# A change to a kernel

A Trainium2 kernel in Tile. Each change is traced through the code before it is run; then its result is given, and at the end why.

## The inputs

From the reference program:

~~~python
kernel_name = 'mk_gnn_resnorm_d1_gnn_r16_466f2a'
~~~

The reference program's inputs, by name, type and shape:

~~~text
x: float32 [3125, 128]
src: int32 [100000]
dst: int32 [100000]
edge_type_5: int32 [100000]
L0_gnn_W_Q: float32 [5, 8, 128, 16]
L0_gnn_W_K: float32 [5, 8, 128, 16]
L0_gnn_W_V: float32 [5, 8, 128, 16]
L0_gnn_attn_bias: float32 [5, 8]
L0_gnn_out_proj_w: float32 [128, 128]
L0_gnn_out_proj_b: float32 [128]
L0_gnn_ln_gamma: float32 [128]
L0_gnn_ln_beta: float32 [128]
~~~

## The kernel

This version passes the check below. Parts that the changes do not touch are left out, as marked.

~~~python
from contextlib import ExitStack
import concourse.bass as bass
import concourse.tile as tile
from concourse import mybir
from concourse._compat import with_exitstack
from concourse.masks import make_identity
F32 = mybir.dt.float32
BF16 = mybir.dt.bfloat16
I32 = mybir.dt.int32
AF = mybir.ActivationFunctionType
ALU = mybir.AluOpType
AX = mybir.AxisListType
PSUM = bass.MemoryType.PSUM
DRAM = bass.MemoryType.DRAM
P = 128
N = 3125
NT = 25
NP = NT * P
R = 5
HEADS = 8
HD = 16
H = 128
E = 100000
C = 782
# ... lines 25 to 27 left out
KVW = 2 * H
SW = H + 2 * HEADS
J = 34
# ... lines 31 to 34 left out
GE = 512
T = GE // P
NGR = -(-E // GE)
HG = 99
HR = NGR - HG
G3 = 3
STEPS = [G3] * ((NGR - 4) // G3) + [2, 2]
NST = len(STEPS)
G0 = [sum(STEPS[:k]) for k in range(NST + 1)]
AT = [(k, i) for k in range(NST) for i in range(STEPS[k])]
WN = 25
WR = WN * R
RH = 3
QN = 8
QR = QN * R
NTILE = -(-E // P)
LANES = R * HEADS
L3 = G3 * LANES
SEG = 64
WIDE = GE + 2 * SEG
MW = WIDE + 1
# ... lines 56 to 64 stand in the diff
    ctx: ExitStack,
    tc: tile.TileContext,
    x: bass.AP,
    src: bass.AP,
    dst: bass.AP,
    edge_type: bass.AP,
    w_q: bass.AP,
    w_k: bass.AP,
    w_v: bass.AP,
    attn_bias: bass.AP,
    out_w: bass.AP,
    out_b: bass.AP,
    gamma: bass.AP,
    beta: bass.AP,
    out: bass.AP,
):
    nc = tc.nc
    flag = ctx.enter_context(tc.tile_pool(name="flag", bufs=1))
# ... lines 83 to 93 left out
assert G0[-1] == NGR
# ... lines 95 to 98 left out
def full_at(b):
    last = P * E // N * (b + 1) + slack(b + 1)
    return -(-min(E, last) // GE) - 1 if b < NT - 1 else NGR - 1
def tiles_of(g):
    return -(-min(GE, E - g * GE) // P)
def block_of(g):
    return min(
        b for b in range(NT)
        if b == NT - 1 or P * E // N * (b + 1) - slack(b + 1) >= min(E, (g + 1) * GE)
    )
def windowed_path(
    tc, n_bad_i, x, src, dst, edge_type, w_q, w_k, w_v, attn_bias, out_w, out_b, gamma, beta, out
):
    nc = tc.nc
    ctx = ExitStack()
    const = ctx.enter_context(tc.tile_pool(name="const", bufs=1))
    dram = ctx.enter_context(tc.tile_pool(name="dram", bufs=1, space=DRAM))
    kv_d = dram.tile([((NT - 1) * P + 64) * R, KVW], F32, name="kv_d")
    q_d = dram.tile([NP * R * 3, H], BF16, name="q_d")
    key_d = dram.tile([NGR, GE], BF16, name="key_d")
    msk_d = dram.tile([NGR, MW], BF16, name="msk_d")
    def keep(name, shape, dt=F32):
        return const.tile(shape, dt, name=name)
# ... lines 122 to 128 stand in the diff
    out_wT = keep("out_wT", [P, H])
    gamma_t = keep("gamma_t", [P, H])
    beta_t = keep("beta_t", [P, H])
# ... lines 132 to 141 stand in the diff
    pps = pre.enter_context(tc.tile_pool(name="pps", bufs=1, space=PSUM))
    work = pre.enter_context(tc.tile_pool(name="work", bufs=2))
    ident = keep("ident", [P, P])
    make_identity(nc, ident)
    full = (NT - 1) * P
    xn = keep("xn", [P, NT, H])
    nc.vector.memset(xn[:, NT - 1, :], 0.0)
    fr = load.tile([1, NGR * T], I32, name="fr")
    nc.vector.memset(fr[:, NTILE:], 0)
    wn = load.tile([2 * R * HEADS, H * HD], F32, name="wn")
    wnq = load.tile([R * HEADS, H * HD], F32, name="wnq")
    def load_x(c0, c1):
        nc.sync.dma_start(
            xn[:, c0:c1, :], x[c0 * P : c1 * P].rearrange("(i p) h -> p i h", p=P)
        )
    for s, a in enumerate((w_k, w_v)):
# ... lines 158 to 161 left out
    with nc.allow_non_contiguous_dma(reason="one element of each group"):
        nc.sync.dma_start(
            fr[:, : NTILE - 1],
            dst[: (NTILE - 1) * P].rearrange("(o g i) -> o g i", o=1, i=P)[:, :, 0],
        )
        nc.sync.dma_start(
            fr[:, NTILE - 1 : NTILE],
            dst[(NTILE - 1) * P : (NTILE - 1) * P + 1].rearrange("(o g) -> o g", o=1),
        )
    load_x(4, 10)
    def load_rows(name, a, pad):
        t = load.tile([HG, 2, GE], I32, name=name)
        nc.vector.memset(t[:, 1, :], pad)
        nc.sync.dma_start(t[:, 0, :], a[: HG * GE].rearrange("(g i) -> g i", i=GE))
        nc.sync.dma_start(
            t[: HR - 1, 1, :], a[HG * GE : (NGR - 1) * GE].rearrange("(g i) -> g i", i=GE)
        )
        rest = E - (NGR - 1) * GE
        nc.gpsimd.dma_start(
            t[HR - 1 : HR, 1, :rest], a[(NGR - 1) * GE :].rearrange("(g i) -> g i", g=1)
        )
        return t
    mid = SEG + 1
    dst_w = load.tile([HG, 2, mid + GE + SEG], I32, name="dst_w")
    nc.vector.memset(dst_w[:, 1, :], FAR)
    nc.vector.memset(dst_w[:, 0, :mid], -1)
    def rows_of(first, n):
        return bass.AP(
            tensor=dst.tensor, offset=dst.offset + first * GE - mid, ap=[[GE, n], [1, mid + GE + SEG]]
        )
    nc.sync.dma_start(dst_w[1:HG, 0, :], rows_of(1, HG - 1))
    nc.sync.dma_start(dst_w[: HR - 1, 1, :], rows_of(HG, HR - 1))
# ... lines 194 to 196 left out
    rest = E - (NGR - 1) * GE
# ... lines 198 to 251 left out
        (nc.scalar.copy if b in (1, 3) else nc.vector.tensor_copy)(xT, tp)
# ... lines 253 to 340 left out
        for n, (c0, c1) in enumerate(((0, 4), (4, 8), (8, 10))):
# ... lines 342 to 355 left out
    near = load.tile([HG, 2, T], F32, name="near")
    typr = load.tile([HG, 2, GE], F32, name="typr")
    def keys_a():
        nc.vector.tensor_copy(base, dst_r[:, :, 0])
        basef = load.tile([HG, 2], F32, name="basef")
        nc.vector.tensor_copy(basef, base)
        for s in range(2):
            nc.vector.tensor_scalar(
                keyr[:, s, :], dst_r[:, s, :], basef[:, s : s + 1], float(R),
                op0=ALU.subtract, op1=ALU.mult,
            )
        nc.vector.tensor_copy(near, keyr[:, :, ::P])
    def to_rows(rows, t):
        nc.scalar.dma_start(rows[:HG, :], t[:, 0])
        for p0, p1 in ((0, HR - 1), (HR - 1, HR)):
            nc.scalar.dma_start(rows[HG + p0 : HG + p1, :], t[p0:p1, 1])
    def keys_b():
        nc.vector.tensor_tensor(keyr, keyr, typ_r, op=ALU.add)
        keyb = load.tile([HG, 2, GE], BF16, name="keyb")
        nc.vector.tensor_tensor(
            keyb.rearrange("g s (t i) -> g (s t) i", i=P),
            keyr.rearrange("g s (t i) -> g (s t) i", i=P),
            near.rearrange("g s t -> g (s t)")[:, :, None].to_broadcast([HG, 2 * T, P]),
            op=ALU.subtract,
        )
        to_rows(key_d, keyb)
    def keys_c():
        nc.vector.scalar_tensor_tensor(
            kvrow.rearrange("g s i -> g (s i)"), src_r.rearrange("g s i -> g (s i)"), float(R),
            typ_r.rearrange("g s i -> g (s i)"), op0=ALU.mult, op1=ALU.add,
        )
        nc.scalar.copy(typr, typ_r)
    msk = load.tile([HG, 2, MW], BF16, name="msk")
    def masks_a():
        nc.vector.memset(msk[:, :, WIDE:], -BIG)
        nc.vector.tensor_tensor(
            msk[:, :, :WIDE], dst_w[:, :, :WIDE], dst_w[:, :, 1 : WIDE + 1], op=ALU.not_equal
# ... lines 393 to 395 left out
        to_rows(msk_d, msk)
    def along(a, s, put):
        ep = pps.tile([P, T, HG], F32, name="ep", tag="wp", bufs=2)
        for t in range(T):
            nc.tensor.transpose(ep[:, t, :], a[:, s, t * P : (t + 1) * P], ident[:HG, :HG])
        n = HR if s else HG
        put(ep[:, :, :n], slice(s * HG, s * HG + n), n)
    def put_idx(ep, g, n):
        nc.vector.tensor_copy(idx[:, :, g], ep)
    def put_key(ep, g, n):
        nc.scalar.mul(nkey[:, :, g], ep, -1.0)
    def turn_types(s):
        ep = pps.tile([P, T, HG], F32, name="ep", tag="wp", bufs=2)
        for t in range(T):
# ... lines 410 to 426 stand in the diff
            srt[:, :, : GE - 1], dst_r[:, :, : GE - 1], dst_r[:, :, 1:], op=ALU.is_gt
        )
    def count_rows():
        nc.vector.tensor_reduce(vio[:HG, 0:1], srt[:, :, : GE - 1], AX.XY, ALU.add)
    def short_rows():
        nc.vector.tensor_tensor(
            srt[:, :, : GE - SEG], dst_r[:, :, : GE - SEG], dst_r[:, :, SEG:], op=ALU.is_equal
        )
    def count_short():
        nc.vector.tensor_reduce(vio[:HG, 1:2], srt[:, :, : GE - SEG], AX.XY, ALU.add)
    lrf = load.tile([1, 2, NGR], F32, name="lrf")
    def wide_ends():
        nc.vector.tensor_copy(lrf[:, 0, :], lr)
        nc.vector.tensor_tensor(lrf[:, 1, :], lrf[:, 0, :], frf, op=ALU.subtract)
        nc.vector.tensor_scalar(
            lrf[:, 1, :], lrf[:, 1, :], float(WN - 1), None, op0=ALU.is_gt, op1=ALU.add,
            accum_out=vio[0:1, 2:3],
        )
    def counted(col, a, b, op):
        n = a.shape[-1]
        nc.vector.tensor_tensor(lrf[:, 1, :n], a, b, op=op)
        nc.vector.tensor_reduce(vio[0:1, col : col + 1], lrf[:, 1, :n], AX.X, ALU.add)
    def sorted_ends():
        counted(3, lrf[:, 0, : NGR - 1], frf[:, 1:], ALU.is_gt)
# ... lines 451 to 454 left out
    def short_tiles():
        spans = load.tile([HG, 2, T], F32, name="spans")
# ... lines 457 to 459 left out
        nc.vector.tensor_scalar(
            spans, spans, float(QN - 1), None, op0=ALU.is_gt, op1=ALU.add,
            accum_out=vio[:HG, 6:7],
        )
        last = load.tile([1, 1], F32, name="last")
        nc.vector.tensor_tensor(
            last, lr[:, NGR - 1 :], fr[:, NTILE - 1 : NTILE], op=ALU.subtract
        )
        nc.vector.tensor_scalar(
            vio[0:1, 7:8], last, float(QN - 1), None, op0=ALU.is_gt
        )
    def checks():
        vp = pps.tile([P, 8], F32, name="vp", tag="tr", bufs=2)
        nc.tensor.matmul(vp, ones, vio, start=True, stop=True)
        nc.vector.tensor_reduce(vio[:, 0:1], vp, AX.X, ALU.add)
        nc.vector.tensor_scalar_add(n_bad_i, vio[0:1, 0:1], -float(PADS + 1))
# ... lines 476 to 509 left out
    for b in range(NT):
        if b + 4 < NT:
            xT[b + 4] = turn(b + 4)
        table(b, xT.pop(b))
        for f in side.get(b, ()):
            f()
    types(1, (3, 4))()
    def store_rows(b, q3):
        nc.sync.dma_start(
            q_d[b * P * R * 3 : (b + 1) * P * R * 3, :].rearrange("(p c) h -> p (c h)", c=3 * R),
            q3.rearrange("p r s h -> p (r s h)"),
        )
    first_q = 4
    live = {}
    def groups(k):
        return range(G0[k], G0[k + 1]) if 0 <= k < NST else ()
    def starts(table, a, b, engine):
        _, at = nc.values_load_multi_w_load_instructions(
            table[0:1, a:b],
            engines=[engine],
            min_val=0,
            max_val=(N - 1) * (R * 3 if table is first15 else 1),
            skip_runtime_bounds_check_because="destinations are nodes",
        )
# ... lines 534 to 553 stand in the diff
        nc.tensor.transpose(tp, xn[:, b, :], ident)
        made["xt", b] = xt = work.tile([P, P], F32, name="xT", bufs=6)
        nc.scalar.copy(xt, tp)
        made["q3", b] = work.tile([P, R, 3, H], BF16, name="q3", bufs=3)
    def product_q(b, c0, c1):
        n_ = c1 - c0
        pr = pps.tile([P, 4, H], F32, name="pr", tag="pr", bufs=4)
        nc.tensor.matmul(pr[:, :n_], made["xt", b], wq[:, c0:c1, :], start=True, stop=True)
        made["pr", b, c0] = pr[:, :n_]
        nc.scalar.copy(made["q3", b][:, c0:c1, 0, :], pr[:, :n_])
    def parts_q(b, c0, c1):
        pr, q3 = made["pr", b, c0], made["q3", b][:, c0:c1]
        nc.vector.tensor_tensor(pr, pr, q3[:, :, 0, :], op=ALU.subtract)
        nc.scalar.copy(q3[:, :, 1, :], pr)
        nc.vector.tensor_tensor(q3[:, :, 2, :], pr, q3[:, :, 1, :], op=ALU.subtract)
    halves = [(b, c0, c1) for b in range(first_q) for c0, c1 in ((0, RH), (RH, R))]
    fetch_keys(0)
    fetch_keys(1)
    turned_q(0)
    turned_q(1)
    for n, (b, c0, c1) in enumerate(halves):
        product_q(b, c0, c1)
        if c0 and b + 2 < first_q:
            turned_q(b + 2)
        for h in halves[max(n - 1, 0) : n] + (halves[-1:] if n == len(halves) - 1 else []):
            parts_q(*h)
            if h[1]:
                store_rows(h[0], made["q3", h[0]])
    count_short()
# ... lines 583 to 598 stand in the diff
        live["tp", b] = tp
    def turned(b):
        live["xT", b] = xT = flow.tile([P, P], F32, name="xTq", bufs=1)
        nc.scalar.copy(xT, live.pop(("tp", b)))
    def queries(b, c0, c1):
        if c0 == 0:
            live["q3", b] = flow.tile([P, R, 3, H], BF16, name="q3", bufs=1)
        pr = ps.tile([P, c1 - c0, H], F32, name="prq", tag="fin")
        nc.tensor.matmul(pr, live["xT", b], wq[:, c0:c1, :], start=True, stop=True)
        live["pr", b, c0] = pr, live["q3", b][:, c0:c1], c1 - c0
    def first_part(b, c0):
        pr, q3, n = live["pr", b, c0]
        nc.scalar.copy(q3[:, :, 0, :], pr)
    def remainder(b, c0):
        pr, q3, n = live.pop(("pr", b, c0))
        nc.vector.tensor_tensor(pr, pr, q3[:, :, 0, :], op=ALU.subtract)
        live["rem", b, c0] = pr, q3
    def second_part(b, c0):
        rem, q3 = live["rem", b, c0]
        nc.scalar.copy(q3[:, :, 1, :], rem)
    def third_part(b, c0):
        rem, q3 = live.pop(("rem", b, c0))
        nc.vector.tensor_tensor(q3[:, :, 2, :], rem, q3[:, :, 1, :], op=ALU.subtract)
    def store_q(b):
        live.pop(("xT", b))
        store_rows(b, live.pop(("q3", b)))
    def fetch_masks(k):
        n = len(groups(k))
        live["mk", k] = mk = flow.tile([L3, MW], BF16, name="mk", bufs=3)
        rows = msk_d[G0[k] : G0[k] + n]
        nc.sync.dma_start(
            mk[: n * LANES, :],
# ... lines 631 to 703 stand in the diff
            ident[p : p + w, p : p + w],
        )
# ... lines 706 to 716 stand in the diff
        nc.scalar.copy(ls[:n], live["lt", k][:n, 2 * SEG : 2 * SEG + GE])
        live["ls", k] = ls
    def scans(k):
        n = len(groups(k)) * LANES
        mk, lt = live.pop(("mk", k)), live["lt", k][:n, SEG : SEG + WIDE]
        nc.vector.tensor_tensor_scan(
            lt, mk[:n, :WIDE], lt, -BIG, op0=ALU.add, op1=ALU.max
        )
        nc.vector.tensor_tensor_scan(
            lt[:, ::-1], mk[:n, WIDE:0:-1], lt[:, ::-1], -BIG, op0=ALU.add, op1=ALU.max
        )
    def less_max(k):
        n = len(groups(k)) * LANES
        lt, ls = live.pop(("lt", k)), live["ls", k]
        nc.vector.scalar_tensor_tensor(
            ls[:n], lt[:n, 2 * SEG : 2 * SEG + GE], floor[:n], ls[:n],
            op0=ALU.max, op1=ALU.subtract,
        )
    def exps(k):
        n = len(groups(k)) * LANES
        ls = live["ls", k]
        nc.scalar.activation(ls[:n], ls[:n], AF.Exp, scale=-0.25)
    def turn_exps(k, tag="small"):
        n = len(groups(k))
        ls = live.pop(("ls", k))
# ... lines 742 to 762 stand in the diff
        at = flow.tile([P, T, WR], F32, name="at", bufs=5)
        n = tiles_of(g)
        for t in range(n):
            nc.scalar.activation(
                at[:, t, :], row_at[:, :WR], AF.Abs, bias=nkey[:, t, g : g + 1], scale=1.0
            )
        nc.scalar.activation(at[:, :n], at[:, :n], AF.Relu, bias=1.0, scale=-1.0)
# ... lines 770 to 776 stand in the diff
        at, wv = live.pop(("at", g)), live["wv", k]
        end = tiles_of(g) - 1
        for t in range(end + 1):
            if g and t == end:
# ... lines 781 to 791 stand in the diff
    def total(k):
        return live["both", k][:, : G3 * PW].rearrange("p (g c) -> p g c", g=G3)
    def norm(k):
        n, pp = len(groups(k)), total(k)
        tot = live["both", k][:, G3 * PW :].rearrange("p (g c) -> p g c", g=G3)[:WR, :n]
        nc.vector.tensor_scalar_add(tot, pp[:WR, :n, H:PW], 1e-12)
        den = flow.tile([WR, G3, HEADS], F32, name="den", bufs=1)[:, :n]
        nc.vector.reciprocal(den, tot)
        o5 = flow.tile([WR, G3, H], F32, name="o5")
        nc.vector.tensor_tensor(
            o5[:, :n].rearrange("p g (k d) -> p g k d", d=HD),
            pp[:WR, :n, :H].rearrange("p g (k d) -> p g k d", d=HD),
            den[:, :, :, None].to_broadcast([WR, n, HEADS, HD]),
            op=ALU.mult,
        )
        live["o5", k] = o5
        live.pop(("both", k))
    def relations(k):
        o5 = live.pop(("o5", k))
        live["nodes", k] = nodes = ps.tile([P, G3, WN], F32, name="nodes", tag="fin")
        for i, g in enumerate(groups(k)):
            nc.tensor.matmul(nodes[:, i], o5[:, i], rsum[:WR], start=True, stop=True)
    def by_node(k):
        for i, f in enumerate(starts(first, G0[k], G0[k + 1], ACTE)):
            nc.scalar.copy(oT[:, bass.ds(f, WN)], live["nodes", k][:, i])
    def project(b, tag="fin"):
        n = min(P, N - b * P)
        pj = ps.tile([P, H], F32, name="pj", tag=tag)
        nc.tensor.matmul(pj[:n], oT[:, b * P : b * P + n], out_wT, start=True, stop=False)
        nc.tensor.matmul(pj[:n], ones[0:1, :n], lift, start=False, stop=True)
        live["pj", b] = pj
    def pair():
        return flow.tile([P, 2, nc.vector.BN_AGGR_DIM], F32, name="mv", bufs=4)
    def moments(mv, h, n):
        stats = flow.tile([P, nc.vector.BN_STATS_DIM], F32, name="stats")
# ... lines 827 to 835 left out
    def residual(b):
        n = min(P, N - b * P)
        xb = xn[:, b, :]
        h = flow.tile([P, H], F32, name="h", bufs=3)
        nc.vector.tensor_tensor(h[:n], live.pop(("pj", b))[:n], xb[:n], op=ALU.add)
        moments(live["mv", b][:, 0, :], h[:n], n)
        live["h", b] = h
    def roots(b, c0=0, c1=2):
        sd = flow.tile([P, 2], F32, name="sd")
        nc.scalar.activation(
            sd[:, c0:c1], live["mv", b][:, c0:c1, 1], AF.Sqrt, bias=eps_t, scale=1.0
        )
        live["sd", b] = sd, c0, c1
    def norms(b):
        sd, c0, c1 = live.pop(("sd", b))
        mv = live["mv", b]
        nc.vector.reciprocal(sd[:, c0:c1], sd[:, c0:c1])
        if b < NT and c0 == 0:
            n = min(P, N - b * P)
            h = live.pop(("h", b))
            nc.vector.scalar_tensor_tensor(
                h[:n], h[:n], mv[:n, 0, 0:1], gamma_t[:n], op0=ALU.subtract, op1=ALU.mult
            )
            y = flow.tile([P, H], F32, name="y")
            nc.vector.scalar_tensor_tensor(
                y[:n], h[:n], sd[:n, 0:1], xn[:n, b, :], op0=ALU.mult, op1=ALU.add
            )
            if ("mv", b + 1) not in live:
                live["mv", b + 1] = pair()
                nc.vector.memset(live["mv", b + 1], 0.0)
            nxt = live["mv", b + 1]
            moments(nxt[:, 1, :], y[:n], n)
            live["y", b] = y
        if b and c1 == 2:
            n = min(P, N - (b - 1) * P)
            z = flow.tile([P, H], F32, name="z")
            nc.vector.tensor_scalar(
                z[:n], live.pop(("y", b - 1))[:n], mv[:n, 1, 0:1], sd[:n, 1:2],
                op0=ALU.subtract, op1=ALU.mult,
            )
            live["z", b - 1] = z
# ... lines 877 to 901 stand in the diff
    fetch_keys(2)
    fetch_rows(2)
    def take(k):
# ... lines 905 to 1065 stand in the diff
    store_z(rest[0])
    roots(NT, 1, 2)
    norms(NT)
    store_z(rest[1])
    ctx.close()
@with_exitstack
def general_path(
    ctx: ExitStack,
    tc: tile.TileContext,
    x: bass.AP,
    src: bass.AP,
    dst: bass.AP,
    edge_type: bass.AP,
    w_q: bass.AP,
    w_k: bass.AP,
    w_v: bass.AP,
    attn_bias: bass.AP,
    out_w: bass.AP,
    out_b: bass.AP,
    gamma: bass.AP,
    beta: bass.AP,
    out: bass.AP,
):
    nc = tc.nc
    const = ctx.enter_context(tc.tile_pool(name="const", bufs=1))
    dram = ctx.enter_context(tc.tile_pool(name="dram", bufs=1, space=DRAM))
    ps = ctx.enter_context(tc.tile_pool(name="ps", bufs=1, space=PSUM))
    q_tab = dram.tile([NROW + 1, QW], F32, name="q_tab")
    kv_tab = dram.tile([NROW + 1, KVW], F32, name="kv_tab")
# ... lines 1095 to 1097 left out
    edges = ctx.enter_context(tc.tile_pool(name="edges", bufs=1))
# ... lines 1099 to 1104 left out
    load = load_ctx.enter_context(tc.tile_pool(name="load", bufs=1))
    def load_edges(name, a, pad):
# ... lines 1107 to 1111 left out
        rest = E - 127 * C
        nc.sync.dma_start(t[127:128, :rest], a[127 * C : E].rearrange("(p c) -> p c", p=1))
# ... lines 1114 to 1138 left out
    before = const.tile([P, P], F32, name="before")
    nc.vector.tensor_scalar(before, step_i, 0.0, None, op0=ALU.is_gt)
# ... lines 1141 to 1155 left out
    def scatter(table, group):
        for j in range(C):
            st = nc.gpsimd.indirect_dma_start(
                out=table[:, :],
                out_offset=bass.IndirectOffsetOnAxis(ap=pos_i[:, j : j + 1], axis=0),
                in_=pay[:, j, :],
                in_offset=None,
# ... lines 1163 to 1171 left out
    def rank_by_digit(n_values):
# ... lines 1173 to 1175 left out
        with tc.For_i(0, n_values, 1):
            nc.vector.tensor_scalar(here, digit, value, None, op0=ALU.is_equal)
            nc.vector.tensor_tensor_scan(run, ones_c, here, 0.0, op0=ALU.mult, op1=ALU.add)
            both = ps.tile([P, 2], F32, name="small", tag="small", bufs=2)
# ... lines 1180 to 1208 left out
    with tc.tile_pool(name="proj", bufs=2) as proj:
# ... lines 1210 to 1246 left out
    with tc.tile_pool(name="hist", bufs=2) as hist:
# ... lines 1248 to 1253 left out
        for g in range(NG):
            hot = hist.tile([P, 2, J, P], BF16, name="hot")
# ... lines 1256 to 1281 left out
        last = hist.tile([P, P], F32, name="last", bufs=1)
        nc.vector.tensor_tensor(last, first[:, :P], ends[:, 0, :], op=ALU.add)
        nc.vector.scalar_tensor_tensor(last, n_edges, 0.0, last, op0=ALU.is_gt, op1=ALU.mult)
        nc.vector.tensor_scalar_add(last_i, last, float(EP))
    idx = edges.tile([P, C, 2], I32, name="idx")
# ... lines 1287 to 1293 left out
    with tc.tile_pool(name="flow", bufs=2) as flow:
        old = None
        for g in range(NG):
            j0 = g * J
            q = flow.tile([P, J, QW], F32, name="q")
            kv = flow.tile([P, J, KVW], F32, name="kv")
            for j in range(J):
                for t, tab, col in ((q, q_tab, 1), (kv, kv_tab, 0)):
                    nc.gpsimd.indirect_dma_start(
                        out=t[:, j, :],
                        out_offset=None,
                        in_=tab[:, :],
                        in_offset=bass.IndirectOffsetOnAxis(
# ... lines 1307 to 1314 left out
            lg = flow.tile([P, J, HEADS], F32, name="lg")
# ... lines 1316 to 1329 left out
            ex = flow.tile([P, 2, J, HEADS], F32, name="ex")
# ... lines 1331 to 1365 left out
            old = st
        nc.vector.tensor_copy(trail, old[:, J - 1, :])
    with tc.tile_pool(name="carry", bufs=1) as carry:
# ... lines 1369 to 1372 left out
        same = carry.tile([P, P], F32, name="same")
# ... lines 1374 to 1381 left out
        shut = carry.tile([P, P], F32, name="shut")
# ... lines 1383 to 1410 left out
        end = carry.tile([P, 1], F32, name="end")
        nc.vector.tensor_reduce(end, lead, AX.X, ALU.add)
        end_i = carry.tile([P, 1], I32, name="end_i")
        nc.vector.tensor_tensor(end_i, end, row0, op=ALU.add)
        got = carry.tile([P, SW], F32, name="got")
        nc.gpsimd.indirect_dma_start(
            out=got,
            out_offset=None,
            in_=states[:, :],
            in_offset=bass.IndirectOffsetOnAxis(ap=end_i, axis=0),
        )
        new = carry.tile([P, SW], F32, name="new")
# ... lines 1423 to 1428 left out
        add = carry.tile([P, H + HEADS], F32, name="add")
# ... lines 1430 to 1440 left out
        nc.gpsimd.indirect_dma_start(
            out=states[:, :],
            out_offset=bass.IndirectOffsetOnAxis(ap=end_i, axis=0),
            in_=new,
            in_offset=None,
        )
    with tc.tile_pool(name="node", bufs=3) as node:
# ... lines 1448 to 1456 left out
        for i in range(NT):
            sg = node.tile([P, R, SW], F32, name="sg")
            for r in range(R):
                a = r * NT + i
                nc.gpsimd.indirect_dma_start(
                    out=sg[:, r, :],
                    out_offset=None,
                    in_=states[:, :],
                    in_offset=bass.IndirectOffsetOnAxis(ap=last_i[:, a : a + 1], axis=0),
# ... lines 1466 to 1509 left out
def kernel(**inputs):
# ... lines 1511 to 1515 left out
    for name in _INS:
        a = np.ascontiguousarray(inputs[name])
        arrays[f"in_{name}"] = a
        args.append(
            nc.dram_tensor(f"in_{name}", a.shape, mybir.dt.from_np(a.dtype), kind="ExternalInput").ap()
        )
    args.append(nc.dram_tensor("out_0", (N, H), F32, kind="ExternalOutput").ap())
# ... lines 1523 to 1526 left out
~~~

## The check

Each version is built for the chip and then run in the instruction-level simulator with its race detector on. The run must end, and the outputs must be finite and agree with the reference within bounds. A version can fail by a data race, a semaphore race, a deadlock, NaN or inf, wrong values, a read of memory that it has not written, or a refusal by the build. The simulator fills memory that was never written with NaN and refuses most reads of bytes that still belong to an earlier tile. Tile gives a tile its slot at its first write; tiles of one tag take their slots in the order in which the code first writes them, while other ready work may be reordered; a deadlock over slots is found when the kernel is built.

## Change 1, to the kernel above

~~~diff
--- before.py
+++ after.py
@@ -56,9 +56,11 @@
 PADS = GE - SEG - (E - (NGR - 1) * GE) + (2 * HG - NGR) * (GE - SEG)
 PW = H + HEADS
 FAR = 4000
-AHEAD = 3
-KVB = 6
+KVB = 5
 KVA = 3
+NT0 = NGR * T
+B0 = [0] + [T * g + 1 for g in G0[1:-1]] + [NT0]
+TB = T * G3 + 1
 SHUT = -(2.0 ** 126)
 @with_exitstack
 def gnn_kernel(
@@ -122,7 +124,7 @@
     idx = keep("idx", [P, T, NGR], I32)
     nkey = keep("nkey", [P, T, NGR])
     over = keep("over", [P, NGR, R])
-    shut = keep("shut", [P, NST, R, T * G3], BF16)
+    shut = keep("shut", [P, R, NT0], BF16)
     first = keep("first", [1, NGR], I32)
     first15 = keep("first15", [1, NGR * T], I32)
     oT = keep("oT", [P, N + WN])
@@ -132,10 +134,10 @@
     floor = keep("floor", [L3, 1])
     lift = keep("lift", [1, H])
     wq = keep("wq", [P, R, H])
-    def kv_tile(i):
-        pool = ctx.enter_context(tc.tile_pool(name=f"kvp{i}", bufs=1))
-        return pool.tile([P, T * G3, KVW], F32, name=f"kv{i}")
-    early = [kv_tile(i) for i in range(KVA)]
+    def kv_tile(name, n):
+        pool = ctx.enter_context(tc.tile_pool(name=f"pool_{name}", bufs=1))
+        return pool.tile([P, n * T * G3, KVW], F32, name=name)
+    early = kv_tile("kv_early", KVA)
     ahead = ctx.enter_context(tc.tile_pool(name="ahead", bufs=1))
     pre = ExitStack()
     load = pre.enter_context(tc.tile_pool(name="load", bufs=1))
@@ -410,17 +412,11 @@
             nc.tensor.transpose(ep[:, t, :], typr[:, s, t * P : (t + 1) * P], ident[:HG, :HG])
         return ep
     def put_typ(ep, s, r):
-        done, g0, n = 0, s * HG, HR if s else HG
-        while done < n:
-            k0 = AT[g0 + done][0]
-            i = STEPS[k0]
-            m = min(sum(c == i for c in STEPS[k0:]), (n - done) // i)
-            nc.vector.tensor_scalar(
-                shut[:, k0 : k0 + m, r, : T * i].rearrange("p k (t i) -> p k t i", i=i),
-                ep[:, :, done : done + m * i].rearrange("p t (k i) -> p k t i", i=i),
-                float(r), SHUT, op0=ALU.not_equal, op1=ALU.mult,
-            )
-            done += m * i
+        n = HR if s else HG
+        nc.vector.tensor_scalar(
+            shut[:, r, s * HG * T : (s * HG + n) * T].rearrange("p (g t) -> p t g", t=T),
+            ep[:, :, :n], float(r), SHUT, op0=ALU.not_equal, op1=ALU.mult,
+        )
     srt = load.tile([HG, 2, GE], BF16, name="srt")
     def sorted_rows():
         nc.vector.tensor_tensor(
@@ -534,20 +530,16 @@
         return at
     SPE, ACTE = mybir.EngineType.SP, mybir.EngineType.Activation
     def fetch_keys(k):
-        gs = groups(k)
-        n = len(gs)
-        live["kt", k] = kt = ahead.tile([3 * QR, G3, GE], BF16, name="kt", bufs=2)
-        nc.sync.dma_start(
-            kt[:, :n].rearrange("w g e -> w (g e)"),
-            key_d[gs[0] : gs[0] + n].rearrange("g e -> (g e)").partition_broadcast(3 * QR),
-        )
+        n = B0[k + 1] - B0[k]
+        live["kt", k] = kt = ahead.tile([3 * QR, TB * P], BF16, name="kt", bufs=2)
+        keys = key_d.rearrange("g e -> (g e)")[B0[k] * P : B0[k + 1] * P]
+        nc.sync.dma_start(kt[:, : n * P], keys.partition_broadcast(3 * QR))
     def fetch_rows(k):
-        gs = groups(k)
-        n = len(gs)
-        live["qw", k] = qw = ahead.tile([3 * QR, T * G3, H], BF16, name="qw", bufs=3)
-        for i, g in enumerate(gs):
-            for t, f in enumerate(starts(first15, g * T, (g + 1) * T, SPE)):
-                nc.sync.dma_start(qw[:, t * n + i, :], q_d[bass.ds(f, 3 * QR), :])
+        live["qw", k] = qw = ahead.tile([3 * QR, TB, H], BF16, name="qw", bufs=3)
+        for a in range(B0[k], B0[k + 1], T):
+            b = min(a + T, B0[k + 1])
+            for j, f in enumerate(starts(first15, a, b, SPE)):
+                nc.sync.dma_start(qw[:, a + j - B0[k], :], q_d[bass.ds(f, 3 * QR), :])
     made = {}
     def turned_q(b):
         tp = pps.tile([P, P], F32, name="tp", tag="tr", bufs=2)
@@ -583,16 +575,31 @@
     checks()
     pre.close()
     ps = ctx.enter_context(tc.tile_pool(name="ps", bufs=1, space=PSUM))
-    kvs_ = early + [kv_tile(i) for i in range(KVA, KVB)]
+    late = kv_tile("kv_late", KVB - KVA)
     flow = ctx.enter_context(tc.tile_pool(name="flow", bufs=2))
+    def place(k):
+        at = k % KVB
+        return (early, at * T * G3) if at < KVA else (late, (at - KVA) * T * G3)
+    def runs(a, b):
+        out_ = []
+        for q in range(a, b):
+            k = AT[q // T][0]
+            kv, at = place(k)
+            at += q - T * G0[k]
+            if out_ and out_[-1][0] is kv and out_[-1][2] == at:
+                out_[-1][2] += 1
+            else:
+                out_.append([kv, at, at + 1])
+        return out_
     def gather(k):
-        kv, n = kvs_[k % KVB], len(groups(k))
-        for i, g in enumerate(groups(k)):
-            for t in range(tiles_of(g)):
-                nc.gpsimd.indirect_dma_start(
-                    out=kv[:, t * n + i, :], out_offset=None, in_=kv_d[:, :],
-                    in_offset=bass.IndirectOffsetOnAxis(ap=idx[:, t, g : g + 1], axis=0),
-                )
+        for q in range(B0[k], min(B0[k + 1], NTILE)):
+            ((kv, at, _),) = runs(q, q + 1)
+            nc.gpsimd.indirect_dma_start(
+                out=kv[:, at, :], out_offset=None, in_=kv_d[:, :],
+                in_offset=bass.IndirectOffsetOnAxis(
+                    ap=idx[:, q % T, q // T : q // T + 1], axis=0
+                ),
+            )
     def turn_q(b):
         tp = ps.tile([P, P], F32, name="tp", tag="fin")
         nc.tensor.transpose(tp, xn[:, b, :], ident)
@@ -631,73 +638,91 @@
             bass.AP(tensor=rows.tensor, offset=rows.offset, ap=[[MW, n], [0, LANES], [1, MW]]),
         )
     def spot(k):
-        n = len(groups(k))
-        hot = ahead.tile([3 * QR, G3, GE], BF16, name="hot", bufs=2)
+        n = (B0[k + 1] - B0[k]) * P
+        hot = ahead.tile([3 * QR, TB * P], BF16, name="hot", bufs=2)
         nc.vector.tensor_scalar(
             hot[:, :n], live.pop(("kt", k))[:, :n], row_in[: 3 * QR], None, op0=ALU.is_equal
         )
         live["hot", k] = hot
     def spread_q(k):
-        hot, qw, n = live.pop(("hot", k)), live.pop(("qw", k)), len(groups(k))
+        hot, qw = live.pop(("hot", k)), live.pop(("qw", k))
+        n = B0[k + 1] - B0[k]
         live["qe", k] = qe = ps.tile([P, T * G3, H], F32, name="qe")
-        for i in range(n):
-            for t in range(T):
-                nc.tensor.matmul(
-                    qe[:, t * n + i, :], hot[:, i, t * P : (t + 1) * P], qw[:, t * n + i, :],
-                    start=True, stop=True,
-                )
+        dest = [qe[:, j, :] for j in range(min(n, T * G3))]
+        if k == 0:
+            live["qe0"] = qe0 = ps.tile([P, H], F32, name="qe0", tag="fin")
+            dest = [qe0] + dest
+        for j in range(n):
+            nc.tensor.matmul(
+                dest[j], hot[:, j * P : (j + 1) * P], qw[:, j, :], start=True, stop=True
+            )
     def heads(a):
         return a.rearrange("p g (k d) -> p g k d", d=HD)
     def products(k):
-        n = T * len(groups(k))
-        kv, qe = kvs_[k % KVB], live.pop(("qe", k))
+        a, b = B0[k], B0[k + 1]
+        qe = live.pop(("qe", k))
+        if k == 0:
+            live["prod0"] = prod = flow.tile([P, 1, H], F32, name="prod0", bufs=1)
+            ((kv, c0, c1),) = runs(0, 1)
+            nc.vector.tensor_tensor(
+                prod[:, 0, :], kv[:, c0, :H], live.pop("qe0"), op=ALU.mult
+            )
+            a = 1
         live["prod", k] = prod = flow.tile([P, T * G3, H], F32, name="prod", bufs=1)
-        nc.vector.tensor_tensor(prod[:, :n], kv[:, :n, :H], qe[:, :n], op=ALU.mult)
+        n = 0
+        for kv, c0, c1 in runs(a, b):
+            m = n + c1 - c0
+            nc.vector.tensor_tensor(prod[:, n:m], kv[:, c0:c1, :H], qe[:, n:m], op=ALU.mult)
+            n = m
     def lanes_of(k):
         if ("lx", k) not in live:
-            live["lx", k] = flow.tile([P, T * (G3 + 1), R, HEADS], F32, name="lx", bufs=3)
+            live["lx", k] = flow.tile([P, T * (G3 + 1), R, HEADS], F32, name="lx", bufs=2)
         return live["lx", k]
-    def near(a, k, p, i):
-        q = slice(p, p + SEG)
+    def closed(a, lg, q0):
+        n, m = lg.shape[1], a.shape[1]
         nc.vector.tensor_tensor(
             a,
-            live["lg", k][q, i : i + 1, :].to_broadcast([SEG, R, HEADS]),
-            shut[q, k, :, i : i + 1].to_broadcast([SEG, R, HEADS]),
+            lg[:, :, None, :].to_broadcast([P, n, R, HEADS]).rearrange(
+                "p (g u) r k -> p g u r k", g=m
+            ),
+            shut[:, :, q0 : q0 + n].rearrange("p r n -> p n r")[:, :, :, None].to_broadcast(
+                [P, n, R, HEADS]
+            ).rearrange("p (g u) r k -> p g u r k", g=m),
             op=ALU.add,
         )
     def logits(k, lg=None):
         n = len(groups(k))
+        lx = lanes_of(k)
+        into = lx.rearrange("p (u j) r k -> p j u r k", u=T)
+        a, m = max(B0[k], 1), B0[k + 1] - max(B0[k], 1)
         if lg is None:
-            lg = ps.tile([P, T * G3 * HEADS], F32, name="lg", tag="small")
-        lg = live["lg", k] = lg[:, : T * n * HEADS].rearrange("p (t k) -> p t k", k=HEADS)
-        nc.vector.tensor_reduce(lg, heads(live.pop(("prod", k))[:, : T * n]), AX.X, ALU.add)
-        if k:
-            near(lanes_of(k - 1)[:SEG, len(groups(k - 1)) + 1], k, 0, 0)
+            lg = ps.tile([P, 2 * T * G3 * HEADS], F32, name="lg", tag="small")
+        if k == 0:
+            l0 = lg[:, T * G3 * HEADS :][:, :HEADS].rearrange("p (t k) -> p t k", k=HEADS)
+            nc.vector.tensor_reduce(l0, heads(live.pop("prod0")), AX.X, ALU.add)
+            closed(into[:, 0:1, T - 1 :], l0, 0)
+            nc.vector.memset(lx[P - SEG :, (T - 2) * (G3 + 1)], 0.0)
+        lg = lg[:, : m * HEADS].rearrange("p (t k) -> p t k", k=HEADS)
+        nc.vector.tensor_reduce(lg, heads(live.pop(("prod", k))[:, :m]), AX.X, ALU.add)
+        if m == T * n:
+            closed(into[:, 1 : n + 1], lg, a)
         else:
-            nc.vector.memset(lanes_of(0)[P - SEG :, (T - 1) * (G3 + 1)], 0.0)
-        lx = lanes_of(k)
-        nc.vector.tensor_tensor(
-            lx.rearrange("p (t j) r k -> p t j r k", t=T)[:, :, 1 : n + 1],
-            lg[:, :, None, :].to_broadcast([P, T * n, R, HEADS]).rearrange(
-                "p (t i) r k -> p t i r k", t=T
-            ),
-            shut[:, k, :, : T * n].rearrange("p r n -> p n r")[:, :, :, None].to_broadcast(
-                [P, T * n, R, HEADS]
-            ).rearrange("p (t i) r k -> p t i r k", t=T),
-            op=ALU.add,
-        )
-        del live["lg", k]
+            closed(into[:, 1:n], lg[:, : T * (n - 1)], a)
+            closed(into[:, n : n + 1, : T - 1], lg[:, T * (n - 1) :], a + T * (n - 1))
+            nc.vector.memset(lx[:SEG, (T - 1) * (G3 + 1) + n], 0.0)
     def pass_on(k):
         n = len(groups(k))
         if k + 1 < NST:
-            nc.scalar.copy(
-                lanes_of(k + 1)[P - SEG :, (T - 1) * (G3 + 1)],
-                live["lx", k][P - SEG :, (T - 1) * (G3 + 1) + n],
-            )
-        else:
-            nc.vector.memset(live["lx", k][:SEG, n + 1], 0.0)
-    def turned_lanes(k, c, p, w, j):
+            lanes_of(k + 1)
+            new, old = (
+                live["lx", j].rearrange("p (u j) r k -> p u j (r k)", u=T)[:, T - 2 :]
+                for j in (k + 1, k)
+            )
+            nc.scalar.copy(new[:, :, 0], old[:, :, n])
+        del live["lx", k]
+    def turned_lanes(k, c, p, w, t, j):
         n = len(groups(k))
+        j += (t + T - 1) % T * (G3 + 1)
         nc.tensor.transpose(
             live["lt", k][: n * LANES, c : c + w],
             live["lx", k][p : p + w, j : j + n].rearrange("p g r k -> p (g r k)"),
@@ -706,11 +731,9 @@
     def turn_logits(k, room=None):
         live["lt", k] = ps.tile([L3, 4 * GE // 2], F32, name="lt") if room is None else room
         for t in range(T):
-            turned_lanes(k, 2 * SEG + t * P, 0, P, t * (G3 + 1) + 1)
-        turned_lanes(k, SEG, P - SEG, SEG, (T - 1) * (G3 + 1))
-    def turn_next(k):
-        turned_lanes(k, 2 * SEG + GE, 0, SEG, 2)
-        del live["lx", k]
+            turned_lanes(k, 2 * SEG + t * P, 0, P, t, 1 if t else 0)
+        turned_lanes(k, SEG, P - SEG, SEG, T - 1, 0)
+        turned_lanes(k, 2 * SEG + GE, 0, SEG, 0, 1)
     def keep_logits(k):
         n = len(groups(k)) * LANES
         ls = flow.tile([L3, GE], F32, name="ls", bufs=3)
@@ -742,21 +765,21 @@
         ex = ps.tile([P, T * G3, HEADS], F32, name="ex", tag=tag)[:, : T * n]
         for t in range(T):
             nc.tensor.matmul(
-                ex[:, t * n : (t + 1) * n], ls[: n * LANES, t * P : (t + 1) * P],
+                ex.rearrange("p (i t) k -> p t i k", t=T)[:, t],
+                ls[: n * LANES, t * P : (t + 1) * P],
                 gather_heads[: n * LANES, :n], start=True, stop=True,
             )
         live["ex", k] = ex
-    def weights(k, wv=None):
+    def weights(k):
         n = T * len(groups(k))
-        if wv is None:
-            wv = flow.tile([P, T * G3, PW], F32, name="wv")
+        live["wv", k] = wv = flow.tile([P, T * G3, PW], F32, name="wv")
         nc.scalar.copy(wv[:, :n, H:], live["ex", k])
-        live["wv", k] = wv
     def weigh(k):
         n = T * len(groups(k))
-        wv, kv, ex = live["wv", k], kvs_[k % KVB], live.pop(("ex", k))
+        wv, ex = live["wv", k], live.pop(("ex", k))
+        kv, at = place(k)
         nc.vector.tensor_tensor(
-            heads(wv[:, :n, :H]), heads(kv[:, :n, H:]),
+            heads(wv[:, :n, :H]), heads(kv[:, at : at + n, H:]),
             ex[:, :, :, None].to_broadcast([P, n, HEADS, HD]), op=ALU.mult,
         )
     def places(g):
@@ -770,7 +793,6 @@
         live["at", g] = at
     def sums(g):
         k, i = AT[g]
-        n = len(groups(k))
         if i == 0 and ("both", k) not in live:
             live["both", k] = ps.tile([P, G3 * (PW + HEADS)], F32, name="both")
         pp = total(k)[:, i]
@@ -781,11 +803,11 @@
                 last, j = AT[g - 1]
                 nc.tensor.matmul(
                     pp[:R], over[:, g, :],
-                    live["wv", last][:, (T - 1) * len(groups(last)) + j, :],
+                    live["wv", last][:, T * j + T - 1, :],
                     start=False, stop=False,
                 )
             nc.tensor.matmul(
-                pp[:WR], at[:, t, :], wv[:, t * n + i, :], start=(t == 0), stop=(t == end)
+                pp[:WR], at[:, t, :], wv[:, T * i + t, :], start=(t == 0), stop=(t == end)
             )
         if i == 0:
             live.pop(("wv", k - 1), None)
@@ -877,25 +899,25 @@
     def store_z(b):
         n = min(P, N - b * P)
         nc.sync.dma_start(out[b * P : b * P + n, :], live.pop(("z", b))[:n, :])
-    done_at = {b: min(AT[full_at(b)][0] + 3, NST + 1) for b in range(NT)}
+    done_at = {b: AT[full_at(b)][0] + 2 for b in range(NT)}
     for b in range(1, NT):
         done_at[b] = max(done_at[b], done_at[b - 1] + 1)
-    done_at[NT] = done_at[NT - 1] + 1
-    block_at = {k: b for b, k in done_at.items()}
+    block_at = {k: b for b, k in done_at.items() if k < NST}
+    rest = [b for b in range(NT) if done_at[b] >= NST]
     q_from = {}
     for b in range(first_q, NT):
-        need = AT[min(g for g in range(NGR) if min(block_of(g) + 1, NT - 1) >= b)][0]
-        q_from[b] = need - 6
+        q = T * min(g for g in range(NGR) if min(block_of(g) + 1, NT - 1) >= b)
+        q_from[b] = max(k for k in range(NST) if B0[k] <= q) - 6
     for b in range(NT - 2, first_q - 1, -1):
         q_from[b] = min(q_from[b], q_from[b + 1] - 2)
     assert q_from[first_q] >= 0
     q_at = {k: b for b, k in q_from.items()}
-    gathered = -1
-    for gathered in range(KVA):
-        gather(gathered)
+    for k in range(KVA):
+        gather(k)
     fetch_rows(0)
     fetch_rows(1)
     fetch_masks(0)
+    fetch_masks(1)
     spot(0)
     spread_q(0)
     spot(1)
@@ -905,161 +927,105 @@
         if k + 3 < NST:
             fetch_keys(k + 3)
             fetch_rows(k + 3)
-        if k + 1 < NST:
-            fetch_masks(k + 1)
-        if block_at.get(k - 2):
-            store_z(block_at[k - 2] - 1)
-    def finish(k):
-        if groups(k):
-            norm(k)
-            relations(k)
-            by_node(k)
-    def shares(k):
-        scans(k)
-        less_max(k)
-        exps(k)
-    def exped(k):
-        turn_exps(k)
-        weights(k)
-    def lanes_turned(k):
-        turn_logits(k)
-        keep_logits(k)
-    for k in range(NST - 1):
-        new, old = k >= 1, bool(groups(k - 2))
+        if k + 2 < NST:
+            fetch_masks(k + 2)
+    for k in range(NST):
+        new, old = k >= 1, k >= 2
         q0 = q_at.get(k)
         q, c0, c1 = (
             (q_at[k - 1], 0, RH) if k - 1 in q_at
             else (q_at[k - 2], RH, R) if k - 2 in q_at else (None, 0, 0)
         )
         done, rooted = block_at.get(k), block_at.get(k - 1)
-        sum_g, place_g = list(groups(k - 2)), list(groups(k - 2))[1:]
+        place_g, sum_g = list(groups(k - 1)), list(groups(k - 1))
         def place_next():
             if place_g:
                 places(place_g.pop(0))
         def sum_next():
             if sum_g:
                 sums(sum_g.pop(0))
-        while gathered + 1 < NST and gathered + 1 <= k + AHEAD:
-            gathered += 1
-            gather(gathered)
         if q is not None:
             queries(q, c0, c1)
             first_part(q, c0)
-        if old:
-            exped(k - 2)
+        place_next()
         if new:
-            lanes_turned(k - 1)
+            weights(k - 1)
         products(k)
-        spread_q(k + 1)
+        if k + 1 < NST:
+            spread_q(k + 1)
         if q is not None:
             remainder(q, c0)
             second_part(q, c0)
-        place_next()
-        if groups(k - 3):
-            norm(k - 3)
+        if old:
+            norm(k - 2)
         if q is not None:
             third_part(q, c0)
-        if groups(k - 3):
-            relations(k - 3)
-            by_node(k - 3)
         if old:
-            weigh(k - 2)
+            relations(k - 2)
+            by_node(k - 2)
+        place_next()
+        logits(k)
+        turn_logits(k)
+        keep_logits(k)
+        if new:
+            weigh(k - 1)
+        if k + KVA < NST:
+            gather(k + KVA)
+        pass_on(k)
+        place_next()
         sum_next()
-        logits(k)
-        pass_on(k)
-        if q0 is not None:
-            turn_q(q0)
-            turned(q0)
-        place_next()
-        if new:
-            turn_next(k - 1)
+        scans(k)
+        if done is not None:
+            project(done)
+        sum_next()
+        sum_next()
+        less_max(k)
+        exps(k)
+        turn_exps(k)
         if k + 2 < NST:
             spot(k + 2)
-        sum_next()
-        if done is not None:
-            project(done)
-        if new:
-            shares(k - 1)
-        take(k)
-        if c0:
-            store_q(q)
-        if groups(k - 1):
-            places(G0[k - 1])
-        sum_next()
         if rooted is not None:
             norms(rooted)
         if done is not None:
             shifted(done)
             residual(done)
-            if k < NST - 2:
-                roots(done)
+            roots(done)
+        if q0 is not None:
+            turn_q(q0)
+            turned(q0)
+        take(k)
+        if c0:
+            store_q(q)
+        if rooted:
+            store_z(rooted - 1)
     k = NST - 1
-    o = k - 2
-    rest = [b for b in range(NT) if done_at[b] >= k]
     begun = rest[0] - 1
-    assert done_at[begun] == k - 1 and rest == [NT - 2, NT - 1]
+    assert rest == [NT - 2, NT - 1] and done_at[begun] < k
     assert full_at(rest[0]) < G0[k] and len(groups(k)) == 2
-    exped(o)
-    lanes_turned(k - 1)
-    places(G0[o] + 1)
-    products(k)
-    norm(o - 1)
-    relations(o - 1)
-    by_node(o - 1)
-    weigh(o)
-    sums(G0[o])
     room = ps.tile([P, T * G3, H], F32, name="qe").rearrange("p n h -> p (n h)")
-    logits(k, room[:, 2 * GE :])
-    turn_next(k - 1)
-    places(G0[o] + 2)
-    pass_on(k)
-    turn_logits(k, room[:L3, : 2 * GE])
-    turn_next(k)
-    sums(G0[o] + 1)
-    scans(k - 1)
-    places(G0[k - 1])
-    keep_logits(k)
-    less_max(k - 1)
-    exps(k - 1)
-    scans(k)
-    exped(k - 1)
-    less_max(k)
-    exps(k)
-    weigh(k - 1)
-    sums(G0[o] + 2)
-    turn_exps(k, "lt")
-    weights(k, kvs_[(k - 3) % KVB][:, :, :PW])
+    live["both", k] = room[:, : G3 * (PW + HEADS)]
+    places(G0[k])
+    weights(k)
+    places(G0[k] + 1)
+    norm(k - 1)
+    relations(k - 1)
+    by_node(k - 1)
     weigh(k)
-    live["both", k - 1] = room[:, 2 * GE : 2 * GE + G3 * (PW + HEADS)]
-    places(G0[k - 1] + 1)
-    sums(G0[k - 1])
-    roots(begun)
-    places(G0[k])
-    norm(o)
-    relations(o)
-    by_node(o)
-    norms(begun)
+    project(rest[0])
     for b in rest:
         shifted(b)
     roots(rest[0], 1, 2)
-    store_z(begun - 1)
     norms(rest[0])
     store_z(begun)
-    sums(G0[k - 1] + 1)
-    places(G0[k] + 1)
-    norm(k - 1)
     sums(G0[k])
-    relations(k - 1)
-    by_node(k - 1)
-    sums(G0[k] + 1)
-    project(rest[0], "small")
-    norm(k)
     residual(rest[0])
     roots(rest[0], 0, 1)
+    sums(G0[k] + 1)
+    norms(rest[0])
+    norm(k)
     relations(k)
     by_node(k)
     project(rest[1])
-    norms(rest[0])
     residual(rest[1])
     roots(rest[1])
     norms(rest[1])
~~~

### Trace

1. Hunks in order.
 - Constants: KVB 6→5, AHEAD dropped, B0/TB added.
 - `shut` becomes [P, R, 784].
 - `kv_tile` makes two tiles, early of 36 and late of 24 columns.
 - `put_typ` becomes one strided write per (s, r).
 - `fetch_keys`, `fetch_rows` and `gather` follow B0 tile ranges; `place` and `runs` are new.
 - `spot`, `spread_q`, `products`: 13 tiles at step 0, with qe0 in tag "fin" and prod0.
 - `logits`, `closed`, `pass_on`, `turned_lanes`: new lx layout, bufs 3→2, lg 192 columns.
 - `turn_exps`, `weights`, `weigh`, `sums`: order T*i+t.
 - Schedule: done_at, q_from, main loop, tail.

2. Counts. NGR = 196, T = 4, NST = 66, STEPS = 64 threes and two twos, NT0 = 784, NTILE = 782. B0 = 0, 13, 25, ..., 769, 777, 784, so steps hold 13, 12, ..., 12, 8 and 7 tiles. TB = 13 covers the largest. `fetch_rows(0)` takes 4+4+4+1 starts, and the last end is 784, the width of first15.

3. Is every kv column gathered before it is read? `gather(0)` writes tiles 0..12: slot 0 columns 0..11, then slot 1 column 0. `products(0)` reads `runs(0,1)` = [early,0,1] and `runs(1,13)` = [early,1,13]. At k=2, tiles 25..35 give early 25..36 and tile 36 gives late 0..1: two runs, since `out_[-1][0] is kv` fails. `gather(2)` covers both. At k=65, tiles 777..783 are slot 0 columns 1..7; tiles 782 and 783 are not gathered (`min(B0[k + 1], NTILE)`), but columns 6 and 7 were written at step 60 in the same tile. Those bytes are finite and initialised, and `sums` stops at `tiles_of(195)` = 2.

4. Does a gather overwrite live data? In iteration k, `gather(k + KVA)` writes slot (k-2)%5 from column 1 and slot (k-1)%5 column 0. The line `weigh(k - 1)` precedes it in the code and is that column's last reader, so Tile's tracked WAR orders the DMA behind it. The Trainium skill says DMAs are ordered by their completion semaphore; Tile generates that wait.

5. `put_typ`: s=0 writes 0..395 and s=1 writes 396..783. Out is [P,4,n] and in is `ep[:, :, :n]`; all 784 columns are filled. The reader `shut[:, :, q0 : q0 + n]` ends at 784.

6. lx layout. `into` maps j,u to column 4u+j. At k=1, tile 13 (group 3, t=1) goes to j=1,u=0; tile 16 (group 4, t=0) goes to j=1,u=3. `turned_lanes` adds `(t + T - 1) % T * (G3 + 1)`: t=0 reads columns 12.. from j=0, and t=1 reads 0.. from j=1. These agree. The left margin reads u=2 from j=0, lanes 64..127; the right margin reads u=3 from j=1, lanes 0..63.
 Who writes j=0? For k≥1, `pass_on(k-1)` copies u=2,3 of j=n on all partitions. At k=0, `closed(into[:, 0:1, T - 1 :], l0, 0)` and the memset of column 8, lanes 64.., do. Column 8's lower lanes are read by no transpose.
 At k=65, m=7: four tiles go to j=1, three (781..783) to j=2,u=0..2, and the memset fills column 14, lanes 0..63, which the right margin reads. Column 13 holds tile 780 and column 12 tile 776 from step 64. Every read has its writer.

7. Operands of `closed`: out merges to [g],[u],[40]; lg merges (g u), then r with step 0, then k; shut gives n, r, k. That is three free dimensions each. One PSUM input (lg), the other SBUF. In `products`, qe (qe0 for the first tile at k = 0) is each instruction's only PSUM input.

8. lx at two buffers: lx(k+1) is first written in `pass_on(k)`, while lx(k) ends at that same call. lx(k+2) arrives one iteration later, when lx(k) is free.

9. PSUM banks: qe 3, lt 2, and fin, small and both 1 each, total 8. lg is 768 bytes and qe0 512 bytes, each inside one bank. Transposes into lt cover columns 64..704, none crossing 512. Each start flag belongs to a complete one-matmul group, except `sums` and `project`, whose banks hold their own groups in sequence; `both(65)` is 432 floats, inside the first bank of room.

10. Tag "small" has one buffer. Does lg(k) block on ex(k-1)? `logits(k)` is written before `weigh(k - 1)`, the last reader of ex(k-1). The first write of lg(k) therefore waits for `weigh(k-1)`. `weigh(k-1)` needs ex(k-1), kv of step k-1 and wv(k-1), which `weights(k - 1)` already allocated; none depends on lg(k). It is ready work and may be scheduled ahead, so no cycle exists. wv(k-1) needs wv(k-3) freed, whose last reader is the first `sums` of step k-2, in iteration k-1.

11. Tag "fin": qe0 ends in `products(0)`, and no query runs at k=0. Later, queries→third_part, relations→by_node, project→residual and turn_q→turned are disjoint in code order, tail included: `residual(rest[0])` precedes `relations(k)`. Tag "qe": `products(k)` precedes `spread_q(k+1)`. Tag "both": `norm(k-2)` precedes the first `sums` of step k-1.

12. ex order: out is `"p (i t) k -> p t i k"` at [:, t], [P,n,8], so ex column is 4i+t, matching kv, wv and `live["wv", last][:, T * j + T - 1, :]`.

13. Query timing. With first need at step s, turning is at s-6 and `store_q` at s-4; `fetch_rows(s)` is issued in `take(s-3)`, later. The max over `B0[k] <= q` correctly moves a group's first tile to the earlier step. The body of `slack` is left out, so q_from[4] ≥ 0 cannot be summed exactly; with 4096 edges a block, block 4 is first needed near group 22, step 6 or 7.

14. Block timing. `sums` of step k runs in iteration k+1 and `by_node` in k+2, before `project(done)` of that iteration. A modest slack gives done_at[23] = 66, done_at[24] = 67 and done_at[22] about 63, so rest = [23, 24], and `norms(22)` runs in the loop. The tail uses mv[23] from it; z22 is stored after `norms(rest[0])` with c0=1; y23 and z23 follow from the later calls. `shifted` is left out, but its calls still precede each `residual`.

15. Space: late loses 12288 bytes, lx 10240 and shut 80. kt, hot and qw gain 1792 and prod0 512. The final phase shrinks. The early phase gains about 1.7 KiB; its total cannot be formed from the printed lines.

16. The riskiest access is lg(k) taking the slot of ex(k-1) before `weigh(k - 1)` in the code; the earlier `weights(k - 1)` line, which allocates wv, leaves weigh ready and closes it. The margin columns of lx close on `pass_on` and the two memsets. The forecast is a pass, with residual doubt about assertions that depend on `slack` and about early-phase space.

Verdict before the run: it passes the check (chance of passing: 82 in 100).

### Result

The version deadlocked.

~~~text
DeadlockException: Deadlock detected!
Tile lg_1271 (needed by I-1272, InstTensorReduce from kernel.py::706) is waiting for a slot of tag 'small' of pool 'ps' (bufs=1); all of that tag's slots are held by ex_1191.
Tile kt_1542 (needed by I-1543, InstDMACopy from kernel.py::536) is waiting for a slot of tag 'kt' (without tag= or offset=, a tile's tag is its name) of pool 'ahead' (bufs=2); all of that tag's slots are held by kt_1198, kt_1358.
If the tiles on a line above must be live at the same time, raise bufs= for their tag or give some of them another tag.
  line 1489, in kernel: with tile.TileContext(nc) as tc:
~~~

## Trying a fix

The message says that `lg_1271`, first written by a VectorE `InstTensorReduce`, waits for the only `small` slot, held by `ex_1191`. `turn_exps(k - 1)` fills that slot, and its last reader is `weigh(k - 1)`, another VectorE instruction. The change put `logits(k)` before that reader; the old loop put `weigh(k - 2)` first. Step 10 counted on `weigh` overtaking the blocked write, and the run shows that it did not. The `kt` line is likely the same stall: `kt_1542` needs the slot of `kt_1198` or `kt_1358`, which is freed by a `spot` written behind `logits`. A repair can place ex's last reader before lg's first write. Moving `weigh` does this; a second `small` buffer would need a ninth PSUM bank. The other printed tags of the loop and the tail have their last readers before the reuse.

~~~diff
--- before.py
+++ after.py
@@ -965,9 +965,9 @@
             by_node(k - 2)
         place_next()
+        if new:
+            weigh(k - 1)
         logits(k)
         turn_logits(k)
         keep_logits(k)
-        if new:
-            weigh(k - 1)
         if k + KVA < NST:
             gather(k + KVA)
~~~

`weights(k - 1)` and `weigh(k - 1)` now both precede `logits(k)`, so ex is free when lg is first written, and `spot` can follow and free kt. The moved call needs only ex, wv and gathered kv columns, all written earlier, and it still precedes `gather(k + KVA)` and the sums. No space is added. The remaining risk is a fault that the deadlock hid, in early-phase space or in values; a pass is likely. Chance of passing: 80 in 100.

The patched version passed the check.

The pass confirms that writing `weigh(k - 1)` before `logits(k)` removes the stall, and the `kt` wait with it. The patched version was not run on a chip. The patch cures the fault and gives up only the change's placing of `weigh` behind `keep_logits(k)`. Moving `logits(k)` and its two followers below `weigh` is the same mend.

## Why change 1 failed

Under `tc.manual_schedule()`, as here, a tag with one slot needs the last use of the old tile written before the first write of the new one where both are on the same engine. The rule rests on how Tile gives slots: a tile takes its slot at its first write, and the slot comes back only after the last access of the tile that holds it. Under `tc.manual_schedule()`, an engine's later instruction does not pass one that waits for a slot. Before the change the loop made ex, weighed with it in the same iteration and wrote lg only after that, and this order protected the tag.

On a chip. The build stops while the instructions are being ordered, so no program exists and nothing reaches a chip.

The trace in hindsight. Step 10 went wrong. It found the exact pair, then closed it with "It is ready work and may be scheduled ahead, so no cycle exists." That assumed a freedom to reorder that `tc.manual_schedule()` takes away here. Step 16 repeated the assumption.

Comparing with the removed lines would have shown that the change moved `weigh` from before `logits(k)` to after it. The allocation of wv by `weights(k - 1)`, on which step 16 relied, removes one prerequisite of `weigh`; it does not place it ahead of the reduce. The patched version differs from the failing one in that order alone, and it passed.

The bank counts of step 9 hold on a recount. Step 15 has a false figure: an lx buffer is 16 columns of 40 floats, 2560 bytes, so going from three buffers to two frees 2560 bytes and not 10240. The final phase still shrinks, and the slip has no part in the failure.

To carry over. When a change reorders a loop whose tiles share a one-buffer tag, check that the last reader of the old tile is written before the first write of the next. With n buffers, where the tiles of the tag have their last readers in the order of their first writes, the same check is made between a tile and the tile n places before it in the tag. Under `tc.manual_schedule()`, do not rely on the scheduler lifting a reader past a slot-blocked instruction of the same engine.
